# A change to a kernel

A Trainium2 kernel in Tile for eight cores. Each change is traced through the code before it is run; then its result is given, and at the end why.

## The inputs

From the reference program:

~~~python
kernel_name = 'mk_macaron_d2_jaxref_r8_523bbe'
~~~

The reference program's inputs, by name, type and shape, before any split over the cores:

~~~text
L0_attn_x: bfloat16 [2, 1024, 256]
L0_attn_w_qkv: bfloat16 [768, 256]
L0_attn_w_proj: bfloat16 [256, 256]
L0_ffn_w_fc: bfloat16 [640, 256]
L0_ffn_w_proj: bfloat16 [256, 640]
L1_attn_wq: bfloat16 [256, 256]
L1_attn_wk: bfloat16 [256, 64]
L1_attn_wv: bfloat16 [256, 64]
L1_attn_wo: bfloat16 [256, 256]
L1_ffn_w1: bfloat16 [1024, 256]
L1_ffn_b1: bfloat16 [1024]
L1_ffn_w2: bfloat16 [256, 1024]
L1_ffn_b2: bfloat16 [256]
~~~

## The kernel

This version passes the check below.

~~~python
import concourse.bass as bass
from concourse import mybir
F32 = mybir.dt.float32
BF = mybir.dt.bfloat16
I32 = mybir.dt.int32
ALU = mybir.AluOpType
ACT = mybir.ActivationFunctionType
AX = mybir.AxisListType
def input_shard_spec():
    return {}
def kernel(tc, ins, outs):
    nc = tc.nc
    out = outs[0]
    with (
        tc.sbuf_pool(name="const", bufs=1) as cpool,
        tc.sbuf_pool(name="work", bufs=2) as wpool,
    ):
        Kernel(tc, nc, ins, out, cpool, wpool).run()
def steps(gens, order):
    for k in order.split():
        next(gens[k], None)
class Kernel:
    def __init__(self, tc, nc, ins, out, cpool, wpool):
        self.tc, self.nc, self.ins, self.out = tc, nc, ins, out
        self.c, self.w = cpool, wpool
    def ct(self, shape, dt, name):
        return self.c.tile(shape, dt, name=name)
    def wt(self, shape, dt, name, bufs=2):
        return self.w.tile(shape, dt, name=name, tag=name, bufs=bufs)
    def big(self, shape, dt=F32):
        return self.pp.tile(shape, dt, name="big", tag="big", bufs=2)
    def s1(self, shape, dt=F32):
        return self.pp.tile(shape, dt, name="s1", tag="s1", bufs=4)
    def st(self, shape, dt=F32):
        return self.pp.tile(shape, dt, name="st", tag="st", bufs=self.stb)
    def pv(self, shape, dt=F32):
        return self.pp.tile(shape, dt, name="pv", tag="pv", bufs=1)
    def misc(self, shape, dt=F32):
        return self.st(shape, dt)
    def run(self):
        self.loads()
        x4 = {}
        with self.tc.psum_pool(name="psum", bufs=1) as self.pp:
            self.stb, self.two = 3, True
            self.front(x4)
        for t in range(2):
            self.exchange(t)
        with self.tc.psum_pool(name="psum1", bufs=1) as self.pp:
            self.stb, self.two = 3, False
            with self.tc.manual_schedule(engines={mybir.EngineType.PE, mybir.EngineType.DVE, mybir.EngineType.Activation}):
                self.attn1(x4)
    def front(self, x4):
        nc = self.nc
        E = mybir.EngineType
        xa, xb = {}, {}
        yT = self.ct([128, 2, 16, 2, 8], BF, "yT")
        with self.tc.manual_schedule(engines={E.PE, E.DVE, E.Activation, E.Pool}):
            g = {
                "x": self.ffn0(self.x2[0], xb, 0, True), "y": self.ffn0(self.x2[1], xb, 1, True),
                "p": self.prep_ffn1(),
            }
            self.startup(xa, g)
            g.update({"a": self.attn0(0, xa, yT), "b": self.attn0(1, xa, yT), "d": self.dummies()})
            steps(g, "a b a b a b a b a b x y a b a b x y p a b a b x y a b a b a b a b p a b a b a b x y d a b x y p")
            nc.scalar.activation(out=self.warm[:], in_=self.last_e, func=ACT.Gelu)
            g.update({"m": self.mid(0, yT, xb, x4), "n": self.mid(1, yT, xb, x4)})
            steps(g, "m n m n m n m n m n m n p m n p m n m n m n m n p p p p m n m n m m n n m n m n m n m n d m n m n m n m n")
            for k in g.values():
                for _ in k:
                    pass
            nc.scalar.activation(out=self.warm[:], in_=self.last_r, func=ACT.Exp)
    def mid(self, t, yT, xb, x4):
        x2 = yield from self.l0_proj(t, yT, xb)
        r = {}
        yield from self.ffn0(x2, r, 0)
        x = yield from self.ffn1(r[0], f"x4_{t}")
        x4[t] = x
        self.x4done.append(t)
        yield from self.kv_send(t, x)
    def dummies(self):
        while len(self.x4done) < 2:
            src = self.wqkvT
            ps = self.pv([128, 512])
            for _ in range(6):
                self.nc.tensor.matmul(ps[:], lhsT=self.ident[:], rhs=src[:, 0, 0:512], start=True, stop=True)
            yield 0
    def startup(self, xa, g):
        nc = self.nc
        self.x4done = []
        self.consts_a()
        s1 = self.abs_sum(self.wfc, "fc", False)
        s2 = self.abs_sum(self.wpr, "pr", False)
        self.consts_b()
        self.alloc_l1()
        self.wfcT = self.ct([128, 2, 640], BF, "wfcT")
        self.wprT = self.ct([128, 5, 256], BF, "wprT")
        self.wqkvT = self.ct([128, 2, 768], BF, "wqkvT")
        self.wqrep = self.ct([128, 2, 16, 8, 16], BF, "wqrep")
        f = [self.ffn0(self.x1[t], xa, t) for t in range(2)]
        am1, thr1 = self.thresholds(s1, 640 * 256, 1e-5, 0.7, "fc")
        am2, thr2 = self.thresholds(s2, 640 * 256, 1e-5, 0.7, "pr")
        self.ternary(self.wfc[:].rearrange("p a b -> p (a b)"), thr1)
        for kt in range(2):
            self.transpose_kt(self.wfc, self.wfcT, [kt], self.st([128, 1, 640], BF))
        steps({"f": f[0], "h": f[1]}, "f h f h f h")
        tern_pr = self.ternary_steps(self.wpr[:].rearrange("p a b -> p (a b)"), thr2)
        next(tern_pr)
        steps(g, "p p")
        next(f[0])
        next(f[1])
        for _ in tern_pr:
            pass
        self.c0 = self.ct([128, 1], F32, "c0")
        nc.vector.tensor_scalar(out=self.c0[:], in0=am1[:], scalar1=am1[:, 0:1], scalar2=0.5, op0=ALU.mult, op1=ALU.mult)
        nc.vector.tensor_scalar(out=self.c0[:], in0=self.c0[:], scalar1=am2[:, 0:1], scalar2=None, op0=ALU.mult)
        next(f[0])
        self.transpose_kt(self.wpr, self.wprT, [0, 1, 2], self.st([128, 3, 256], BF))
        self.transpose_kt(self.wpr, self.wprT, [3, 4], self.pv([128, 2, 256], BF))
        steps(g, "p p")
        next(f[1])
        steps(g, "x y x y x y")
        next(f[0])
        for kt in range(2):
            self.transpose_kt(self.wqkv, self.wqkvT, [kt], self.st([128, 1, 768], BF))
        next(f[1])
        next(f[0])
        next(f[1])
        for kt in range(2):
            nc.vector.tensor_copy(
                out=self.wqrep[:, kt],
                in_=self.wqkvT[:, kt, 0:256].rearrange("p (i d) -> p i d", d=16).unsqueeze(2).broadcast_to([128, 16, 8, 16]),
            )
        next(f[0])
        next(f[1])
        steps(g, "p p p p")
    def loads(self):
        nc = self.nc
        ins = {k: (a[:, :, :] if len(a.shape) == 3 else a[:, :] if len(a.shape) == 2 else a[:]) for k, a in self.ins.items()}
        x = ins["L0_attn_x"]
        def load(eng, name, key, shape, n=None):
            t = self.ct(shape, BF, name)
            src = ins[key] if n is None else ins[key].rearrange("(n p) d -> p n d", p=128)
            eng.dma_start(out=t[:], in_=src)
            return t
        sy, sc, g = nc.sync, nc.scalar, nc.gpsimd
        self.wfc = load(sy, "wfc", "L0_ffn_w_fc", [128, 5, 256], 5)
        self.wpr = load(sc, "wpr", "L0_ffn_w_proj", [128, 2, 640], 2)
        self.warm = self.ct([128, 1], F32, "warm")
        nc.vector.memset(self.warm[:], 0.0)
        nc.scalar.activation(out=self.warm[:], in_=self.warm[:], func=ACT.Exp)
        pid = sy.partition_id()
        b, cc = pid // 4, pid % 4
        xf = x.flatten_outer_dims()
        x1 = self.ct([128, 2, 256], BF, "x1")
        sy.dma_start(out=x1[:], in_=xf[bass.ds(pid * 256, 256), :].rearrange("(t p) d -> p t d", p=128))
        self.wqkv = load(sy, "wqkv", "L0_attn_w_qkv", [128, 6, 256], 6)
        xv = x.rearrange("b (i c t) d -> b c i t d", c=4, t=16)
        x2 = self.ct([128, 2, 256], BF, "x2")
        for t in range(2):
            src = xv[bass.ds(b, 1), bass.ds(cc, 1), t * 8 : (t + 1) * 8]
            sy.dma_start(out=x2[:, t, :], in_=src[0, 0])
        self.x1 = [x1[:, t, :] for t in range(2)]
        self.x2 = [x2[:, t, :] for t in range(2)]
        self.w1 = load(sy, "w1", "L1_ffn_w1", [128, 8, 256], 8)
        self.w2 = load(sy, "w2", "L1_ffn_w2", [128, 2, 1024], 2)
        self.wp0 = load(sy, "wp0", "L0_attn_w_proj", [128, 2, 256], 2)
        self.b1 = self.ct([128, 1024], BF, "b1")
        self.b2 = self.ct([128, 256], BF, "b2")
        nc.vector.memset(self.b1[:], 0.0)
        nc.vector.memset(self.b2[:], 0.0)
        sy.dma_start(out=self.b1[0:1, :], in_=ins["L1_ffn_b1"].unsqueeze(0))
        sy.dma_start(out=self.b2[0:1, :], in_=ins["L1_ffn_b2"].unsqueeze(0))
        self.wq = load(sy, "wq", "L1_attn_wq", [128, 2, 256], 2)
        self.wk = load(sy, "wk", "L1_attn_wk", [128, 2, 64], 2)
        self.wv = load(sy, "wv", "L1_attn_wv", [128, 2, 64], 2)
        self.wo = self.ct([64, 4, 256], BF, "wo")
        wov = ins["L1_attn_wo"].rearrange("(j h d) e -> h j d e", h=4, d=8)
        for h in range(4):
            sy.dma_start(out=self.wo[:, h, :], in_=wov[h])
    def iota(self, name, shape, pat, base=0, cm=0, dt=F32):
        return self._iota(name, shape, pat, base, cm, dt)
    def eq(self, name, shape, pat, col, dt=BF):
        r = self.iota(name + "_r", shape, pat)
        o = self.ct(shape, dt, name)
        self.nc.vector.tensor_scalar(out=o[:], in0=r[:], scalar1=col[:, 0:1], scalar2=None, op0=ALU.is_equal)
        return o
    def eqp(self, name, shape, pat, col, dt=BF):
        r = self.iota(name + "_r", shape, pat)
        o = self.ct(shape, dt, name)
        self.nc.gpsimd.tensor_scalar(out=o[:], in0=r[:], scalar1=col[:, 0:1], scalar2=None, op0=ALU.is_equal)
        return o
    def consts_a(self):
        v, g = self.nc.vector, self.nc.gpsimd
        self.pf = self.iota("pf", [128, 1], [[0, 1]], 0, 1)
        self.ident = self.eq("ident", [128, 128], [[1, 128]], self.pf)
        self.onesf = self.ct([128, 128], F32, "onesf")
        g.memset(self.onesf[:], 1.0)
        self.nhalf = self.ct([128, 1], F32, "nhalf")
        g.memset(self.nhalf[:], -0.5)
        pi = self.iota("pi", [128, 1], [[0, 1]], 0, 1, I32)
        def icol(name, s1, op0, s2=None, op1=None):
            a = self.ct([128, 1], I32, name + "_i")
            if op1 is None:
                v.tensor_scalar(out=a[:], in0=pi[:], scalar1=s1, scalar2=None, op0=op0)
            else:
                v.tensor_scalar(out=a[:], in0=pi[:], scalar1=s1, scalar2=s2, op0=op0, op1=op1)
            f = self.ct([128, 1], F32, name)
            v.tensor_copy(out=f[:], in_=a[:])
            return f
        self.ic = {}
        self.ic['p15'] = icol("p15", 15, ALU.bitwise_and)
        self.ic['pd16'] = icol("pd16", 4, ALU.logical_shift_right)
        self.ic['p31'] = icol("p31", 31, ALU.bitwise_and)
        self.ic['p24'] = icol("p24", 24, ALU.bitwise_and)
        self.ic['p16s'] = icol("p16s", 16, ALU.bitwise_and, 2, ALU.logical_shift_left)
    def consts_b(self):
        nc = self.nc
        v = g = nc.gpsimd
        p15 = self.ic['p15']
        pd16 = self.ic['pd16']
        self.maskA = self.eqp("maskA", [128, 256], [[1, 16], [0, 16]], p15)
        self.maskU = self.eqp("maskU", [128, 128], [[1, 8], [0, 16]], pd16)
        self.onesblk = self.eqp("onesblk", [128, 8], [[1, 8]], pd16)
        self.maskAf = self.eqp("maskAf", [128, 16], [[1, 16]], p15, F32)
        self.maskUf = self.eqp("maskUf", [128, 8], [[1, 8]], pd16, F32)
        self.p15 = p15
        p31 = self.ic['p31']
        p24 = self.ic['p24']
        p16s = self.ic['p16s']
        tq = self.ct([128, 1], F32, "tq")
        v.tensor_tensor(out=tq[:], in0=p15[:], in1=p16s[:], op=ALU.add)
        self.iq = self.eqp("iq", [128, 128], [[0, 4], [1, 32]], p31)
        def colmask(name, val):
            o = self.ct([128, 1], F32, name)
            v.tensor_scalar(out=o[:], in0=p24[:], scalar1=float(val), scalar2=None, op0=ALU.is_equal)
            return o
        self.mlK, self.mlQ, self.onesK = colmask("mlK", 8), colmask("mlQ", 16), colmask("onesK", 24)
        self.tq = tq
        self.wr = self.iota("wr", [128, 224], [[16, 7], [64, 2], [1, 16]], -48)
        self.ones1 = self.ct([128, 128], BF, "ones1")
        g.memset(self.ones1[:], 1.0)
    def consts_c(self):
        v = self.nc.vector
        pidv = v.partition_id()
        cc = pidv % 4
        self.negm = self.ct([128, 128], BF, "negm")
        v.tensor_scalar(out=self.negm[:], in0=self.wr[:, bass.ds(96 - cc * 32, 128)], scalar1=self.tq[:, 0:1], scalar2=-1e30, op0=ALU.is_gt, op1=ALU.mult)
        self.slot = (pidv // 4) * 4
    def _iota(self, name, shape, pat, base, cm, dt):
        t = self.ct(shape, dt, name)
        kw = {} if dt == I32 else {"allow_small_or_imprecise_dtypes": True}
        self.nc.gpsimd.iota(t[:], pattern=pat, base=base, channel_multiplier=cm, **kw)
        return t
    def abs_sum(self, w, name, on_act):
        nc = self.nc
        flat = w[:].rearrange("p a b -> p (a b)")
        s = self.ct([128, 2], F32, name + "_s")
        hf = flat.shape[1] // 2
        nc.vector.tensor_reduce(out=s[:, 0:1], in_=flat[:, 0:hf], axis=AX.X, op=ALU.add, apply_absolute_value=True)
        junk = self.wt([128, 640], BF, "junk", 1)
        nc.scalar.activation(out=junk[:, :hf], in_=flat[:, hf:], func=ACT.Abs, accum_out=s[:, 1:2])
        nc.vector.tensor_reduce(out=s[:, 0:1], in_=s[:], axis=AX.X, op=ALU.add)
        return s
    def abs_sum_act(self, w, name):
        flat = w[:].rearrange("p a b -> p (a b)")
        s = self.ct([128, 4], F32, name + "_s")
        for i in range(4):
            junk = self.wt([128, 640], BF, "junk", 1)
            self.nc.scalar.activation(out=junk[:, :512], in_=flat[:, i * 512 : (i + 1) * 512], func=ACT.Abs, accum_out=s[:, i : i + 1])
            yield 0
        return s
    def thresholds(self, s, n, eps, k, name):
        nc = self.nc
        ps = self.st([128, 1])
        nc.tensor.matmul(ps[:], lhsT=self.onesf[:], rhs=s[:, 0:1], start=True, stop=True)
        am = self.ct([128, 1], F32, name + "_am")
        nc.vector.tensor_scalar(out=am[:], in0=ps[:], scalar1=1.0 / n, scalar2=eps, op0=ALU.mult, op1=ALU.max)
        thr = self.ct([128, 2], F32, name + "_thr")
        nc.vector.tensor_scalar(out=thr[:, 0:1], in0=am[:], scalar1=k, scalar2=None, op0=ALU.mult)
        nc.vector.tensor_scalar(out=thr[:, 1:2], in0=am[:], scalar1=-k, scalar2=None, op0=ALU.mult)
        return am, thr
    def ternary(self, w, thr, on_pool=False):
        for _ in self.ternary_steps(w, thr, on_pool):
            pass
    def ternary_steps(self, w, thr, on_pool=False):
        nc = self.nc
        n = w.shape[1]
        a = self.wt([128, 1280], BF, "tern_a", 2)
        b = self.wt([128, 1280], BF, "tern_b", 2)
        nc.vector.tensor_scalar(out=a[:, :n], in0=w, scalar1=thr[:, 0:1], scalar2=None, op0=ALU.is_gt)
        yield 0
        nc.vector.tensor_scalar(out=b[:, :n], in0=w, scalar1=thr[:, 1:2], scalar2=None, op0=ALU.is_lt)
        (nc.gpsimd if on_pool else nc.vector).tensor_tensor(out=w, in0=a[:, :n], in1=b[:, :n], op=ALU.subtract)
    def transpose_kt(self, w, o, kts, ps):
        nc = self.nc
        A = w.shape[1]
        for k, kt in enumerate(kts):
            for a in range(A):
                nc.tensor.transpose(ps[:, k, a * 128 : (a + 1) * 128], w[:, a, kt * 128 : (kt + 1) * 128], self.ident[:])
        nc.scalar.copy(out=o[:, kts[0] : kts[-1] + 1, :], in_=ps[:])
    def prep_ffn1(self):
        self.wp0T = self.ct([128, 2, 256], BF, "wp0T")
        self.w1T = self.ct([128, 2, 1024], BF, "w1T")
        self.w2T = self.ct([128, 8, 256], BF, "w2T")
        w1f, w2f = self.w1[:].rearrange("p a b -> p (a b)"), self.w2[:].rearrange("p a b -> p (a b)")
        s1 = yield from self.abs_sum_act(self.w1, "w1")
        s2 = yield from self.abs_sum_act(self.w2, "w2")
        for s in (s1, s2):
            self.nc.vector.tensor_reduce(out=s[:, 0:1], in_=s[:], axis=AX.X, op=ALU.add)
        am1, thr1 = self.thresholds(s1, 1024 * 256, 1e-8, 0.5, "w1")
        am2, thr2 = self.thresholds(s2, 1024 * 256, 1e-8, 0.5, "w2")
        yield 0
        self.transpose_kt(self.wp0, self.wp0T, [0, 1], self.pv([128, 2, 256], BF))
        yield 0
        for i in range(2):
            self.ternary(w1f[:, i * 1024 : (i + 1) * 1024], thr1, True)
        self.prep_l1attn()
        yield 0
        for i in range(2):
            self.ternary(w2f[:, i * 1024 : (i + 1) * 1024], thr2)
            yield 0
        for kt in range(2):
            self.transpose_kt(self.w1, self.w1T, [kt], self.pv([128, 1, 1024], BF))
            yield 0
        for q in range(2):
            self.transpose_kt(self.w2, self.w2T, [4 * q + k for k in range(4)], self.pv([128, 4, 256], BF))
            yield 0
    def prep_l1attn(self):
        nc = self.nc
        self.consts_c()
        for kt in range(2):
            for grp in range(2):
                src = self.wq[:, kt, grp * 128 : (grp + 1) * 128].rearrange("p (j h d) -> p h j d", j=4, h=4)
                srk = self.wk[:, kt, grp * 32 : (grp + 1) * 32].rearrange("p (j d) -> p j d", j=4)
                for rep in range(3):
                    nc.gpsimd.tensor_copy(out=self.wqA[:, kt, grp, :, :, rep * 8 : rep * 8 + 8], in_=src)
                    nc.gpsimd.tensor_copy(out=self.wkA[:, kt, grp, :, rep * 8 : rep * 8 + 8], in_=srk)
        nc.gpsimd.tensor_copy(out=self.wvP[:], in_=self.wv[:].rearrange("p k (j d) -> p k d j", d=8))
    def alloc_l1(self):
        g = self.nc.gpsimd
        self.wqA = self.ct([128, 2, 2, 4, 4, 32], BF, "wqA")
        self.wkA = self.ct([128, 2, 2, 4, 32], BF, "wkA")
        g.memset(self.wqA[:], 0.0)
        g.memset(self.wkA[:], 0.0)
        self.wvP = self.ct([128, 2, 8, 8], BF, "wvP")
        self.KT = self.ct([128, 2, 8, 128], BF, "KT")
        self.V = self.ct([128, 8, 8, 32], BF, "V")
        g.memset(self.V[:], 0.0)
        g.memset(self.V[:, :, :, 8:9], 1.0)
        self.Qt = [self.ct([128, 2, 512], BF, f"Qt{t}") for t in range(2)]
        self.KV = [self.ct([128, 3, 128], BF, f"KV{t}") for t in range(2)]
        self.KVall = [self.ct([128, 8, 384], BF, f"KVall{t}") for t in range(2)]
        self.Mst = [self.ct([128, 4, 128], BF, f"Mst{i}") for i in range(4)]
        for m in self.Mst:
            g.memset(m[:], 0.0)
        for t in range(2):
            g.memset(self.KV[t][64:128, 2, :], 0.0)
    def stats(self, x):
        nc = self.nc
        st = self.wt([128, 6], F32, "bnst", 6)
        nc.vector.bn_stats(out=st[:], in_=x)
        mv = self.wt([128, 2], F32, "bnmv", 6)
        nc.vector.bn_aggr(out=mv[:], in_=st[:])
        return mv
    def rstd(self, mv, name="rs"):
        nc = self.nc
        rs = self.wt([128, 1], F32, name, 4)
        ve = self.wt([128, 1], F32, name + "_v", 4)
        nc.vector.tensor_scalar(out=ve[:], in0=mv[:, 1:2], scalar1=1e-5, scalar2=None, op0=ALU.add)
        nc.gpsimd.tensor_tensor(out=rs[:], in0=ve[:], in1=self.nhalf[:], op=ALU.pow)
        return rs
    def tr2(self, xn, copy=None):
        nc = self.nc
        ps = self.st([128, 2, 128], BF)
        for kt in range(2):
            nc.tensor.transpose(ps[:, kt, :], xn[:, kt * 128 : (kt + 1) * 128], self.ident[:])
        xnT = self.wt([128, 2, 128], BF, "xnT", 4)
        (copy or nc.vector.tensor_copy)(out=xnT[:], in_=ps[:])
        return xnT
    def ln(self, x, gap=False):
        nc = self.nc
        mv = yield from self.stats_steps(x)
        rs = self.rstd(mv)
        if gap:
            yield 1
        xn = self.wt([128, 256], BF, "xn", 4)
        nc.vector.tensor_scalar(out=xn[:], in0=x, scalar1=mv[:, 0:1], scalar2=rs[:, 0:1], op0=ALU.subtract, op1=ALU.mult)
        return xn
    def stats_steps(self, x):
        nc = self.nc
        st = self.wt([128, 6], F32, "bnst", 6)
        nc.vector.bn_stats(out=st[:], in_=x)
        yield 0
        mv = self.wt([128, 2], F32, "bnmv", 6)
        nc.vector.bn_aggr(out=mv[:], in_=st[:])
        yield 0
        return mv
    def center(self, x):
        mv = yield from self.stats_steps(x)
        xn = self.wt([128, 256], BF, "xn", 4)
        self.nc.vector.tensor_scalar(out=xn[:], in0=x, scalar1=mv[:, 0:1], scalar2=None, op0=ALU.subtract)
        return xn, mv
    def inv_var(self, mv, scale):
        nc = self.nc
        r2 = self.wt([128, 1], F32, "r2", 6)
        nc.vector.tensor_scalar(out=r2[:], in0=mv[:, 1:2], scalar1=1e-5, scalar2=None, op0=ALU.add)
        nc.vector.reciprocal(out=r2[:], in_=r2[:])
        nc.vector.tensor_scalar(out=r2[:], in0=r2[:], scalar1=scale, scalar2=None, op0=ALU.mult)
        return r2
    def ffn0(self, x, res, key, side=False):
        nc = self.nc
        xn, mv = yield from self.center(x)
        yield 0
        xnT = self.tr2(xn, nc.scalar.copy if side else None)
        yield 0
        h = self.big([128, 5, 128])
        for n in range(5):
            for kt in range(2):
                nc.tensor.matmul(h[:, n, :], lhsT=self.wfcT[:, kt, n * 128 : (n + 1) * 128], rhs=xnT[:, kt, :], start=kt == 0, stop=kt == 1)
        r = self.wt([128, 5, 128], BF, "ffr")
        nc.scalar.activation(out=r[:], in_=h[:], func=ACT.Relu)
        yield 0
        r2 = self.wt([128, 5, 128], BF, "ffr2")
        if side:
            nc.scalar.activation(out=r2[:], in_=r[:], func=ACT.Square)
        else:
            nc.vector.tensor_tensor(out=r2[:], in0=r[:], in1=r[:], op=ALU.mult)
        sc = self.inv_var(mv, self.c0[:, 0:1])
        yield 0
        y = self.st([128, 256])
        for n in range(5):
            nc.tensor.matmul(y[:], lhsT=r2[:, n, :], rhs=self.wprT[:, n, :], start=n == 0, stop=n == 4)
        yield 0
        xo = self.wt([128, 256], F32, "xres", 6)
        nc.vector.scalar_tensor_tensor(out=xo[:], in0=y[:], scalar=sc[:, 0:1], in1=x, op0=ALU.mult, op1=ALU.add)
        res[key] = xo[:]
        yield 0
    def ffn1(self, x, name):
        xn = yield from self.ln(x)
        h = self.ffn1_bias()
        yield 0
        xnT = self.tr2(xn)
        yield 0
        return (yield from self.ffn1_core(x, xnT, h, name, F32, 0))
    def ffn1_bias(self):
        if self.two:
            t = self.big([128, 8, 128])
            h = [t[:, 0:4], t[:, 4:8]]
        else:
            h = [self.s1([128, 4, 128])[:] for _ in range(2)]
        for n in range(8):
            self.nc.tensor.matmul(h[n // 4][:, n % 4, :], lhsT=self.b1[:, n * 128 : (n + 1) * 128], rhs=self.ones1[:], start=n % 4 == 0, stop=False, skip_group_check=True)
        return h
    def ffn1_core(self, x, xnT, h, name, odt, gap):
        nc = self.nc
        r = self.wt([128, 8, 128], BF, "f1r")
        for hf in range(2):
            for n in range(hf * 4, hf * 4 + 4):
                for kt in range(2):
                    nc.tensor.matmul(h[hf][:, n % 4, :], lhsT=self.w1T[:, kt, n * 128 : (n + 1) * 128], rhs=xnT[:, kt, :], start=False, stop=kt == 1, skip_group_check=True)
            nc.scalar.activation(out=r[:, hf * 4 : hf * 4 + 4, :], in_=h[hf], func=ACT.Gelu)
            self.last_r = r[:, 7, 0:1]
            yield gap
        y = self.st([128, 256])
        nc.tensor.matmul(y[:], lhsT=self.ones1[:], rhs=self.b2[:], start=True, stop=False)
        for n in range(8):
            nc.tensor.matmul(y[:], lhsT=r[:, n, :], rhs=self.w2T[:, n, :], start=False, stop=n == 7)
        xo = self.ct([128, 256], odt, name)
        nc.vector.scalar_tensor_tensor(out=xo[:], in0=y[:], scalar=0.5, in1=x, op0=ALU.mult, op1=ALU.add)
        yield gap
        return xo[:]
    def attn0(self, t, xa, yT):
        nc = self.nc
        xn, mv = yield from self.center(xa[t])
        yield 0
        xnT = self.tr2(xn)
        yield 0
        W = self.wqkvT
        kv = self.st([128, 512])
        kps, vps = kv[:, 0:256].rearrange("p (a b) -> p a b", a=2), kv[:, 256:512]
        for jt in range(2):
            for kt in range(2):
                nc.tensor.matmul(kps[:, jt, :], lhsT=W[:, kt, 256 + jt * 128 : 256 + (jt + 1) * 128], rhs=xnT[:, kt, :], start=kt == 0, stop=kt == 1)
        for kt in range(2):
            nc.tensor.matmul(vps, lhsT=xnT[:, kt, :], rhs=W[:, kt, 512:768], start=kt == 0, stop=kt == 1)
        KTt = self.wt([128, 2, 128], BF, "a0k")
        nc.scalar.copy(out=KTt[:], in_=kps)
        Vt = self.wt([128, 16, 16], BF, "a0v")
        nc.scalar.copy(out=Vt[:].rearrange("p a b -> p (a b)"), in_=vps)
        yield 0
        Vx = self.wt([128, 16, 16, 16], BF, "a0vx")
        mA = self.maskA[:].rearrange("p (a d) -> p a d", a=16)
        def vx(eng, a0, a1):
            eng.tensor_tensor(
                out=Vx[:, :, a0:a1, :],
                in0=Vt[:].unsqueeze(2).broadcast_to([128, 16, a1 - a0, 16]),
                in1=mA[:, a0:a1, :].unsqueeze(1).broadcast_to([128, 16, a1 - a0, 16]), op=ALU.mult,
            )
        Q = self.wt([128, 16, 128], BF, "a0q")
        for half in range(2):
            qps = self.big([128, 8, 128])
            for i8 in range(8):
                i = half * 8 + i8
                for kt in range(2):
                    lhs = self.wqrep[:, kt, i].rearrange("p j d -> p (j d)")
                    nc.tensor.matmul(qps[:, i8, :], lhsT=lhs, rhs=xnT[:, kt, :], start=kt == 0, stop=kt == 1)
            nc.scalar.copy(out=Q[:, half * 8 : (half + 1) * 8, :], in_=qps[:])
            vx(*((nc.gpsimd, 8, 13) if half == 0 else (nc.vector, 0, 4)))
            yield 0
        sps = self.st([128, 16, 16])
        for half in range(2):
            for jt in range(2):
                pr = self.wt([128, 8, 128], BF, "a0p", 4)
                nc.vector.tensor_tensor(
                    out=pr[:],
                    in0=Q[:, half * 8 : (half + 1) * 8, :],
                    in1=KTt[:, jt, :].unsqueeze(1).broadcast_to([128, 8, 128]),
                    op=ALU.mult,
                )
                for i8 in range(8):
                    nc.tensor.matmul(sps[:, half * 8 + i8, jt * 8 : (jt + 1) * 8], lhsT=pr[:, i8, :], rhs=self.onesblk[:], start=True, stop=True)
            yield 0
            if half == 0:
                for a in range(13, 16):
                    nc.scalar.activation(out=Vx[:, :, a, :], in_=Vt[:], func=ACT.Copy, scale=self.maskAf[:, a : a + 1])
                rs = self.rstd(mv, "rs0")
                r2q = self.inv_var(mv, 0.25)
                yield 0
        vx(nc.vector, 4, 8)
        m = self.wt([128, 16], F32, "a0m")
        nc.vector.tensor_reduce(out=m[:], in_=sps[:], axis=AX.X, op=ALU.max)
        yield 0
        s = self.wt([128, 16, 16], F32, "a0s")
        nc.vector.tensor_tensor(out=s[:], in0=sps[:], in1=m[:].unsqueeze(2).broadcast_to([128, 16, 16]), op=ALU.subtract)
        yield 0
        e = self.wt([128, 16, 16], F32, "a0e")
        nc.scalar.activation(out=e[:], in_=s[:], func=ACT.Exp, scale=r2q[:, 0:1])
        self.last_e = e[:, 0, 0:1]
        yield 0
        l = self.wt([128, 16], F32, "a0l")
        nc.vector.tensor_reduce(out=l[:], in_=e[:], axis=AX.X, op=ALU.add)
        yield 0
        nc.vector.reciprocal(out=l[:], in_=l[:])
        nc.vector.tensor_scalar(out=l[:], in0=l[:], scalar1=rs[:, 0:1], scalar2=None, op0=ALU.mult)
        P = self.wt([128, 16, 16], BF, "a0P")
        nc.vector.tensor_tensor(out=P[:].rearrange("p j i -> p i j"), in0=e[:], in1=l[:].unsqueeze(2).broadcast_to([128, 16, 16]), op=ALU.mult)
        yield 0
        R = self.wt([128, 16, 8, 16], BF, "a0R")
        for u in (6, 7):
            nc.scalar.activation(out=R[:, :, u, :], in_=P[:], func=ACT.Copy, scale=self.maskUf[:, u : u + 1])
        nc.vector.tensor_tensor(
            out=R[:, :, 0:6, :],
            in0=P[:].unsqueeze(2).broadcast_to([128, 16, 6, 16]),
            in1=self.maskU[:].rearrange("p (u i) -> p u i", u=8)[:, 0:6].unsqueeze(1).broadcast_to([128, 16, 6, 16]),
            op=ALU.mult,
        )
        yield 0
        ops = self.st([128, 2, 8, 16])
        for half in range(2):
            for j in range(16):
                nc.tensor.matmul(
                    ops[:, half].rearrange("p u i -> p (u i)"),
                    lhsT=Vx[:, j, half * 8 : (half + 1) * 8, :].rearrange("p a d -> p (a d)"),
                    rhs=R[:, j].rearrange("p u i -> p (u i)"),
                    start=j == 0,
                    stop=j == 15,
                )
        for half in range(2):
            nc.scalar.copy(out=yT[:, half, :, t, :], in_=ops[:, half].rearrange("p u i -> p i u"))
        yield 0
    def l0_proj(self, t, yT, xb):
        nc = self.nc
        z = self.st([128, 256])
        for half in range(2):
            nc.tensor.matmul(
                z[:],
                lhsT=yT[:, half, t * 8 : (t + 1) * 8].rearrange("p i a b -> p (i a b)"),
                rhs=self.wp0T[:, half, :],
                start=half == 0,
                stop=half == 1,
            )
        xo = self.wt([128, 256], F32, "xres", 6)
        nc.vector.tensor_tensor(out=xo[:], in0=z[:], in1=xb[t], op=ALU.add)
        yield 0
        return xo[:]
    def kv_send(self, t, x):
        nc, tc = self.nc, self.tc
        xn = yield from self.ln(x)
        yield 0
        xnT = self.tr2(xn)
        yield 0
        kps = self.st([128, 3, 128])
        for grp in range(2):
            for kt in range(2):
                nc.tensor.matmul(kps[:, grp, :], lhsT=self.wkA[:, kt, grp].rearrange("p j r -> p (j r)"), rhs=xnT[:, kt, :], start=kt == 0, stop=kt == 1)
        for kt in range(2):
            nc.tensor.matmul(kps[0:64, 2, :], lhsT=self.wvP[:, kt].rearrange("p d j -> p (d j)"), rhs=xnT[:, kt, :], start=kt == 0, stop=kt == 1)
        KV = self.KV[t]
        ak = self.wt([128, 2, 128], BF, "ak")
        nc.scalar.activation(out=ak[:], in_=kps[:, 0:2, :], func=ACT.Copy, scale=self.mlK[:, 0:1])
        nc.vector.scalar_tensor_tensor(out=KV[:, 0:2, :], in0=kps[:, 0:2, :], scalar=self.onesK[:, 0:1], in1=ak[:], op0=ALU.add, op1=ALU.subtract)
        nc.scalar.copy(out=KV[0:64, 2, :], in_=kps[0:64, 2, :])
        yield 0
        for grp in range(2):
            qps = self.st([128, 4, 128])
            for h in range(4):
                for kt in range(2):
                    nc.tensor.matmul(qps[:, h, :], lhsT=self.wqA[:, kt, grp, h].rearrange("p j r -> p (j r)"), rhs=xnT[:, kt, :], start=kt == 0, stop=kt == 1)
            aq = self.wt([128, 4, 128], BF, "aq")
            nc.scalar.activation(out=aq[:], in_=qps[:], func=ACT.Copy, scale=self.mlQ[:, 0:1])
            nc.vector.tensor_tensor(
                out=self.Qt[t][:, grp].rearrange("p (g h q) -> p h g q", g=4, h=4),
                in0=qps[:].rearrange("p h (g q) -> p h g q", g=4),
                in1=aq[:].rearrange("p h (g q) -> p h g q", g=4),
                op=ALU.subtract,
            )
            yield 0
    def exchange(self, t):
        tc = self.tc
        ev, KV = self.KVall[t], self.KV[t]
        mine = KV[:].rearrange("p a b -> p (a b)")
        with tc.collective(replica_groups=[list(range(8))], shared_outs=[ev[:]], sems=1) as cc:
            (recv,) = cc.sems
            inc = cc.remote_dma_broadcast_einops(ev[:], mine, remote_sem=recv, repeat="R p f -> S p R f")
            cc.wait_inc(recv, inc, acquire=[ev[:]])
    def kv_recv(self, t):
        nc = self.nc
        ev = self.KVall[t]
        for s in range(2):
            nc.vector.tensor_copy(
                out=self.KT[:, s, t * 4 : (t + 1) * 4, :].rearrange("p g (c q) -> p g c q", c=4),
                in_=ev[:, bass.ds(self.slot, 4), s * 128 : (s + 1) * 128].rearrange("p c (g q) -> p g c q", g=4),
            )
        VT = self.wt([64, 4, 128], BF, "VT")
        nc.vector.tensor_copy(
            out=VT[:].rearrange("p g (c q) -> p g c q", c=4),
            in_=ev[0:64, bass.ds(self.slot, 4), 256:384].rearrange("p c (g q) -> p g c q", g=4),
        )
        return VT
    def v_tr(self, t, VT):
        nc = self.nc
        vps = self.st([128, 4, 64], BF)
        for g in range(4):
            nc.tensor.transpose(vps[:, g, :], VT[:, g, :], self.ident[0:64, 0:64])
        nc.vector.tensor_copy(
            out=self.V[:, t * 4 : (t + 1) * 4, :, 0:8],
            in_=vps[:].rearrange("p g (d j) -> p g j d", j=8),
        )
    def s_items(self, t, grp, gs):
        nc = self.nc
        KT, Qt, Mst = self.KT[:, grp], self.Qt[t][:, grp], self.Mst[2 * t + grp]
        g0 = 4 * t
        items = []
        def mm(S, g, j, lo, hi):
            r = slice(32 * j, 32 * j + 32)
            last = 128 * (g0 + g + 1)
            diag = hi == last
            nc.tensor.matmul(S[:, 0 : hi - lo], lhsT=Qt[r, g * 128 : (g + 1) * 128], rhs=KT[r].rearrange("p a b -> p (a b)")[:, lo:hi], start=True, stop=not diag)
            return diag
        def mm_mask(S, j, n):
            r = slice(32 * j, 32 * j + 32)
            nc.tensor.matmul(S[:, n - 128 : n], lhsT=self.iq[r, :], rhs=self.negm[r, :], start=False, stop=True)
        def mcols(g):
            return Mst[:, g, :].rearrange("p (j r) -> p j r", r=32)[:, :, 24]
        def tile(g, js, lo, hi, dst):
            def fn():
                n = hi - lo
                Ss = [self.s1([128, 512]) for _ in js]
                ds = [mm(S, g, j, lo, hi) for S, j in zip(Ss, js)]
                for S, j, d in zip(Ss, js, ds):
                    if d:
                        mm_mask(S, j, n)
                for k, S in enumerate(Ss):
                    nc.vector.tensor_reduce(out=dst[:, k : k + 1], in_=S[:, 0:n], axis=AX.X, op=ALU.max, negate=True)
            items.append((len(js) * (hi - lo) * 1.04e-3 + 0.07, fn))
        if t == 0:
            for g in gs:
                n = 128 * (g + 1)
                for jp in range(2):
                    tile(g, [2 * jp, 2 * jp + 1], 0, n, mcols(g)[:, 2 * jp : 2 * jp + 2])
        else:
            for g in gs:
                mt = self.wt([128, 2, 4], F32, "mt", 4)
                n = 128 * (g0 + g + 1)
                for ch, (lo, hi) in enumerate(((0, 512), (512, n))):
                    for jp in range(2):
                        tile(g, [2 * jp, 2 * jp + 1], lo, hi, mt[:, ch, 2 * jp : 2 * jp + 2])
                c, f = items[-1]
                def comb(f=f, mt=mt, g=g):
                    f()
                    nc.vector.tensor_tensor(out=mcols(g), in0=mt[:, 0, :], in1=mt[:, 1, :], op=ALU.min)
                items[-1] = (c + 0.07, comb)
        return items
    def q_item(self, t, grp, gs):
        nc = self.nc
        Mst, Qt = self.Mst[2 * t + grp], self.Qt[t][:, grp]
        n, c0 = 128 * len(gs), 128 * gs[0]
        mps = self.st([128, n])
        nc.tensor.matmul(mps[:], lhsT=self.ident[:], rhs=Qt[:, c0 : c0 + n], start=True, stop=False)
        for k, g in enumerate(gs):
            nc.tensor.matmul(mps[:, k * 128 : (k + 1) * 128], lhsT=Mst[:, g, :], rhs=self.ident[:], start=False, stop=k == len(gs) - 1)
        Qa = self.wt([128, 256], BF, "Qa", 4)
        nc.scalar.copy(out=Qa[:, 0:n], in_=mps[:])
        return Qa
    def e_quads(self, t, grp, gs):
        kbs = list(range(4 * t + gs[-1] + 1))
        w = 4 // len(gs)
        return [kbs[i : i + w] for i in range(0, len(kbs), w)]
    def e_item(self, t, grp, gs, pack, j, Qa, other=False):
        nc = self.nc
        KT = self.KT[:, grp]
        g0 = 4 * t
        r = slice(32 * j, 32 * j + 32)
        S = (self.s1 if other else self.st)([128, 512])
        off, spans = 0, []
        for kb in pack:
            k0 = min(k for k, g in enumerate(gs) if g0 + g >= kb)
            c0 = 128 * k0
            n = 128 * len(gs) - c0
            diag = kb == g0 + gs[k0]
            nc.tensor.matmul(S[:, off : off + n], lhsT=KT[r, kb, :], rhs=Qa[r, c0 : c0 + n], start=True, stop=not diag)
            if diag:
                nc.tensor.matmul(S[:, off : off + 128], lhsT=self.negm[r, :], rhs=self.iq[r, :], start=False, stop=True)
            spans.append((kb, c0, off, n))
            off += n
        P = self.wt([128, 512], BF, "P", 14)
        nc.scalar.activation(out=P[:, 0:off], in_=S[:, 0:off], func=ACT.Exp, scale=8.0 ** -0.5)
        return P, spans
    def pv_quad(self, YL, grp, gs, Ps, first, last):
        nc = self.nc
        nsp = len(Ps[0][1])
        for k in range(nsp):
            for j in range(4):
                P, spans = Ps[j]
                kb, c0, off, n = spans[k]
                nc.tensor.matmul(
                    YL[32 * j : 32 * j + 32, gs[0] * 128 + c0 : gs[0] * 128 + c0 + n],
                    lhsT=self.V[:, kb, grp * 4 + j, :], rhs=P[:, off : off + n],
                    start=first and k == 0, stop=last and k == nsp - 1, skip_group_check=True,
                )
    def attn1(self, x):
        nc = self.nc
        phases = [(0, grp, gs) for grp in range(2) for gs in ((0, 1), (2, 3))]
        phases += [(1, 0, (g,)) for g in range(4)] + [(1, 1, (g,)) for g in (3, 2, 1, 0)]
        left = {(t, grp): sum(p[:2] == (t, grp) for p in phases) for t in range(2) for grp in range(2)}
        S = []
        for i, p in enumerate(phases):
            its = self.s_items(*p)
            S += [(i, f, k == len(its) - 1) for k, (c, f) in enumerate(its)]
        E = []
        for i, p in enumerate(phases):
            packs = self.e_quads(*p)
            for k, pk in enumerate(packs):
                for h in range(2):
                    E.append((i, pk, h, k == 0, k == len(packs) - 1))
        Qas, YL, yn, quad = {}, {}, {}, {}
        delayed, held = [], []
        cnt = 0
        def later(n, fn):
            delayed.append((cnt + n, fn))
        def pv(p, Ps, firstq, lastq):
            t, grp, gs = p
            key = (t, grp)
            first = key not in YL
            if first:
                YL[key] = self.pv([128, 512])
            self.pv_quad(YL[key], grp, gs, Ps, first, lastq)
            left[key] -= lastq
            if left[key] == 0:
                ys = self.wt([128, 512], BF, "ys", 2)
                nc.scalar.copy(out=ys[:], in_=YL[key][:])
                later(1, lambda: norm(key, ys))
        def norm(key, ys):
            t, grp = key
            yq = self.st([128, 4, 4, 32], BF)
            for g in range(4):
                nc.tensor.transpose(yq[:, g].rearrange("p j r -> p (j r)"), ys[:, g * 128 : (g + 1) * 128], self.ident[:])
            rl = self.wt([128, 4, 4], F32, "rl", 2)
            nc.vector.reciprocal(out=rl[:], in_=yq[:, :, :, 8])
            if grp == 0:
                yn[t] = self.wt([128, 4, 2, 32], BF, "yn", 2)
            nc.vector.tensor_tensor(
                out=yn[t][:, :, grp, :].rearrange("p g (j d) -> p g j d", d=8),
                in0=yq[:, :, :, 0:8], in1=rl[:].unsqueeze(3).broadcast_to([128, 4, 4, 8]), op=ALU.mult,
            )
            if grp == 1:
                fs = self.finish_steps(t, x[t], yn[t])
                if t == 1:
                    self.last = fs
                else:
                    later(1, lambda: runstep(fs))
        def runstep(fs):
            n = next(fs, None)
            if n == "last":
                held.append(fs)
            elif n is not None:
                later(max(n, 1), lambda: runstep(fs))
        def pump(force=False):
            while True:
                due = [d for d in delayed if force or d[0] <= cnt]
                if not due:
                    return
                d = due[0]
                delayed.remove(d)
                d[1]()
        def qfn(i):
            qa = self.q_item(*phases[i])
            later(1, lambda: Qas.__setitem__(i, qa))
        VTs = {}
        def recv(t):
            VTs[t] = self.kv_recv(t)
            later(2, lambda: self.v_tr(t, VTs[t]))
        si = ei = 0
        recv(0)
        while si < len(S) or ei < len(E):
            jp = None
            if si < len(S):
                i, f, last = S[si]
                if phases[i][0] == 1 and 1 not in VTs:
                    recv(1)
                f()
                si += 1
                if last:
                    later(2, lambda i=i: qfn(i))
            if ei < len(E) and E[ei][0] in Qas:
                i, pk, h, fq, lq = E[ei]
                ei += 1
                p = phases[i]
                ps = quad.setdefault((i, pk[0]), {})
                js = [2, 3] if h == 0 else [0, 1]
                rest = len(E) - ei
                for k, j in enumerate(js):
                    ps[j] = self.e_item(p[0], p[1], p[2], pk, j, Qas[i], k == 1 and si == len(S) and rest >= 4)
                if rest in (3, 1):
                    next(held[0])
                if h == 1:
                    later(2, lambda p=p, q=[ps[j] for j in range(4)], fq=fq, lq=lq: pv(p, q, fq, lq))
            cnt += 1
            pump()
        while any(left.values()):
            cnt += 1
            pump()
        assert len(delayed) == 1
        next(held[0])
        delayed.pop()[1]()
        g = {"A": held[0], "B": self.last}
        steps(g, "A B B B B B A B B B A B B B B")
    def finish_steps(self, t, x, Y):
        nc = self.nc
        yps = self.st([64, 4, 128], BF)
        for g in range(4):
            nc.tensor.transpose(yps[:, g, :], Y[:, g].rearrange("p a b -> p (a b)"), self.ident[:])
        yt = self.wt([64, 4, 4, 32], BF, "yt")
        nc.vector.tensor_copy(out=yt[:].rearrange("p h g q -> p g h q"), in_=yps[:].rearrange("p g (h q) -> p g h q", h=4))
        yield 3
        z = self.st([128, 256])
        for h in range(4):
            nc.tensor.matmul(z[:], lhsT=yt[:, h].rearrange("p g q -> p (g q)"), rhs=self.wo[:, h, :], start=h == 0, stop=h == 3)
        xo = self.ct([128, 256], F32, f"x5_{t}")
        nc.vector.tensor_tensor(out=xo[:], in0=z[:], in1=x, op=ALU.add)
        x = xo[:]
        yield 1
        xn = yield from self.ln(x, True)
        yield 1
        if t == 0:
            xnT = self.tr2(xn)
            yield "last"
        h = self.ffn1_bias()
        yield 1
        if t == 1:
            xnT = self.tr2(xn)
            yield 1
        r = self.wt([128, 8, 128], BF, "f1r")
        def gelu(hf):
            nc.scalar.activation(out=r[:, hf * 4 : hf * 4 + 4, :], in_=h[hf], func=ACT.Gelu)
        for hf in range(2):
            for n in range(hf * 4, hf * 4 + 4):
                for kt in range(2):
                    nc.tensor.matmul(h[hf][:, n % 4, :], lhsT=self.w1T[:, kt, n * 128 : (n + 1) * 128], rhs=xnT[:, kt, :], start=False, stop=kt == 1, skip_group_check=True)
            if t == 1:
                gelu(hf)
            yield 1
        if t == 0:
            gelu(0)
            gelu(1)
            yield 1
        y = self.st([128, 256])
        nc.tensor.matmul(y[:], lhsT=self.ones1[:], rhs=self.b2[:], start=True, stop=False)
        for n in range(8):
            nc.tensor.matmul(y[:], lhsT=r[:, n, :], rhs=self.w2T[:, n, :], start=False, stop=n == 7)
        if t == 0:
            yield 1
        xo = self.ct([128, 256], BF, f"x6_{t}")
        nc.vector.scalar_tensor_tensor(out=xo[:], in0=y[:], scalar=0.5, in1=x, op0=ALU.mult, op1=ALU.add)
        self.emit_out(t, xo[:])
        yield 1
    def emit_out(self, t, x):
        nc, tc = self.nc, self.tc
        ev = nc.dram_tensor(f"gather{t}", [8, 128, 256], BF)[:, :, :]
        with tc.collective(replica_groups=[list(range(8))], shared_outs=[ev], sems=1) as cc:
            (recv,) = cc.sems
            inc = cc.remote_dma_broadcast_einops(ev, x, remote_sem=recv, repeat="R p f -> S R p f")
            cc.wait_inc(recv, inc, acquire=[ev])
        ov = self.out[:, :, :].rearrange("b (i c t) d -> b i c (t d)", c=4, t=16)
        src = ev.rearrange("(b c) (i t) d -> b i c (t d)", c=4, t=16)
        for b, eng in enumerate((nc.sync, nc.scalar) if t else (nc.sync, nc.sync)):
            eng.dma_start(out=ov[b, t * 8 : (t + 1) * 8], in_=src[b])
~~~

## The check

Each version is built for the chip and then run in the instruction-level simulator with its race detector on. The run must end, and the outputs must be finite and agree with the reference within bounds. A version can fail by a data race, a semaphore race, a deadlock, NaN or inf, wrong values, a read of memory that it has not written, or a refusal by the build. The simulator fills memory that was never written with NaN and refuses most reads of bytes that still belong to an earlier tile. Tile gives a tile its slot at its first write; tiles of one tag take their slots in the order in which the code first writes them, while other ready work may be reordered; a deadlock over slots is found when the kernel is built.

## Change 1, to the kernel above

~~~diff
--- before.py
+++ after.py
@@ -896,12 +896,12 @@
         yield 1
     def emit_out(self, t, x):
         nc, tc = self.nc, self.tc
-        ev = nc.dram_tensor(f"gather{t}", [8, 128, 256], BF)[:, :, :]
+        ev = nc.dram_tensor(f"gather{t}", [8, 8, 4096], BF)[:, :, :]
         with tc.collective(replica_groups=[list(range(8))], shared_outs=[ev], sems=1) as cc:
             (recv,) = cc.sems
-            inc = cc.remote_dma_broadcast_einops(ev, x, remote_sem=recv, repeat="R p f -> S R p f")
+            inc = cc.remote_dma_broadcast_einops(ev, x, remote_sem=recv, repeat="R (i t) f -> S i R (t f)", sizes={"t": 16})
             cc.wait_inc(recv, inc, acquire=[ev])
-        ov = self.out[:, :, :].rearrange("b (i c t) d -> b i c (t d)", c=4, t=16)
-        src = ev.rearrange("(b c) (i t) d -> b i c (t d)", c=4, t=16)
+        ov = self.out[:, :, :].rearrange("b (i c t) d -> i b (c t d)", c=4, t=16)
+        src = ev.rearrange("i (b c) x -> i b (c x)", b=2)
         for b, eng in enumerate((nc.sync, nc.scalar) if t else (nc.sync, nc.sync)):
-            eng.dma_start(out=ov[b, t * 8 : (t + 1) * 8], in_=src[b])
+            eng.dma_start(out=ov[t * 8 : (t + 1) * 8, b], in_=src[:, b])
~~~

### Trace

1. The diff, in order.
 - `ev` goes from DRAM `[8, 128, 256]` to DRAM `[8, 8, 4096]`, BF, under the same name `gather{t}`.
 - The broadcast pattern goes from `"R p f -> S R p f"` to `"R (i t) f -> S i R (t f)"`, with `sizes={"t": 16}`. It touches `ev`, `x` and the semaphore `recv`.
 - `ov` and `src` get new views, and the two `dma_start` calls index them with `b` second. No SBUF tile, pool tag or PSUM bank changes.

2. Space. 8·128·256 = 262,144 elements; 8·8·4096 = 262,144 elements. Both are 512 KiB of DRAM. No on-chip size moves.

3. What does a local row mean? `x` is `xo[:]`, `[128, 256]`, whose tokens descend from `x2`, loaded by `src[0, 0]` of `xv[bass.ds(b, 1), bass.ds(cc, 1), t * 8 : (t + 1) * 8]`. That source is `[8, 16, 256]` as (i, t, d) filling 128 partitions, so partition p = 16·i + t. The pattern's `(i t)` with t = 16 gives i = 8 and the same split.

4. Where does each rank write? Rank R puts partition 16i+t, column f, at `ev[i, R, 256·t + f]`, flat 32768·i + 4096·R + 256·t + f.
 - R = 0, i = 0: flat 0 to 4095.
 - R = 3, i = 4: 143360 to 147455.
 - R = 7, i = 7: 258048 to 262143, the last element.
 For a fixed i the eight ranks occupy eight disjoint 4096-element runs, so their union is the whole buffer. No byte is written twice, and none is left unwritten. The ranks' runs now interleave; is that an overlap? Only their bounding ranges cross, while the bytes do not.

5. Is the SBUF side legal? The Trainium skill's DMA page warns that an SBUF pattern whose non-leading dim steps whole partitions is mis-addressed. Could `(i t)` become such a pattern? The source AP handed over is still `x`, `[128, 256]`, one partition step. Destination rows need the three dims (8, 16, 256) with strides 32768, 256, 1, which do not merge to 128 rows, since 16·256 = 4096 is not 32768. The `x2` load pairs exactly these shapes, a 3-D DRAM side against a 2-D SBUF side. Whether the helper leaves the source at 128 rows or splits it is not in the printed code, nor is its acceptance of `sizes` or of a pattern without `p`. That remains a build risk and no fault can be shown.

6. Semaphore. `inc = cc.remote_dma_broadcast_einops(...)` still supplies the count for `cc.wait_inc(recv, inc, acquire=[ev])`. If the finer split alters the number of increments, the returned `inc` feeds the wait. Each call of `emit_out` has its own `recv` and its own `gather{t}`, so t = 0 and t = 1 do not share counts. The wait with `acquire=[ev]` stands before both reading DMAs.

7. The output view. `out` is `[2, 1024, 256]`, with 1024 = 16·4·16. `i b (c t d)` has strides 16384 for i, 262144 for b, and c, t, d at 4096, 256, 1, which merge into a run of 16384. `ov` is `[16, 2, 16384]`. For t = 0 the slice is i 0..7, for t = 1 it is 8..15; each gives `[8, 16384]`.

8. The source view. `i (b c) x -> i b (c x)` with b = 2 gives c = 4; strides 32768, 16384, then 4096 and 1 merging to 16384. `src[:, b]` is `[8, 16384]`, equal to the destination shape.
 First element check: b = 0, i = 0, offset 0 reads rank 0, t = 0, and lands at token 0.
 Middle: b = 1, i = 5, offset 2·4096 + 3·256 reads rank 6, local row 83; with t = 1 it lands at token 13·64 + 2·16 + 3 = 867. Rank 6 has b = 1, cc = 2, and its tile 1 row 83 was loaded from i = 13, c = 2, t = 3, which is token 867.
 Last: b = 1, i = 7, offset 16383 reads rank 7 row 127 and lands at token 1023, column 255. All agree.

9. DMA limits and ordering. Runs are 32 KiB, below the 64 KiB row named in the DMA page, and eight rows are nowhere near 65,535 descriptors. The slowest dim is 8 both before and after, so at most eight engines are used, which is a speed matter. The four writes to `out` are disjoint in b or in i, so the sync and scalar queues need no order between them.

10. Weighing. The index map is a consistent permutation and coverage is complete. The riskiest new access is the broadcast into interleaved `ev[i, R, :]` runs; `cc.wait_inc(recv, inc, acquire=[ev])` closes it for the readers. A refusal by the helper over the split partition dim is the main remaining doubt. The forecast is that the version passes.

Verdict before the run: it passes the check (chance of passing: 69 in 100).

### Result

The version passed the check.

## Why change 1 passed

A near version read memory that it had not written, or went out of bounds:

~~~text
concourse.bass_interp.WorkerFailure: Worker process crashed during simulation: 1 (exit code 1), 3 (exit code 1), 4 (exit code 1), 5 (exit code 1), 6 (exit code 1), 7 (exit code 1), 8 (exit code 1)
Worker 1 raised ValueError: a0vx_2709: access pattern [[32768, 8], [1, 16384]] at element offset 0, with 2-byte elements, spans bytes [0, 32768) of each partition, counted from the tensor's first byte there, but the tensor's bytes there are [0, 8192). On trn2 a run past the end does not wrap into the next partition: it lands on whatever is allocated after the tensor in the same one. Keep the access inside the tensor, or allocate one tensor that covers the whole range
[cut]
~~~

From that version to this one:

~~~diff
--- before.py
+++ after.py
@@ -897,11 +897,11 @@
     def emit_out(self, t, x):
         nc, tc = self.nc, self.tc
-        ev = self.wt([128, 16, 16, 16], BF, "a0vx")[0:64].rearrange("p a b d -> p a (b d)")
+        ev = nc.dram_tensor(f"gather{t}", [8, 8, 4096], BF)[:, :, :]
         with tc.collective(replica_groups=[list(range(8))], shared_outs=[ev], sems=1) as cc:
             (recv,) = cc.sems
-            inc = cc.remote_dma_broadcast_einops(ev, x, remote_sem=recv, repeat="R (i t) f -> S (i R) t f", sizes={"t": 16})
+            inc = cc.remote_dma_broadcast_einops(ev, x, remote_sem=recv, repeat="R (i t) f -> S i R (t f)", sizes={"t": 16})
             cc.wait_inc(recv, inc, acquire=[ev])
-        ov = self.out[:, :, :].rearrange("b (i c t) d -> b i c (t d)", c=4, t=16)
-        src = ev.rearrange("(i b c) t d -> b i c (t d)", b=2, c=4)
+        ov = self.out[:, :, :].rearrange("b (i c t) d -> i b (c t d)", c=4, t=16)
+        src = ev.rearrange("i (b c) x -> i b (c x)", b=2)
         for b, eng in enumerate((nc.sync, nc.scalar) if t else (nc.sync, nc.sync)):
-            eng.dma_start(out=ov[b, t * 8 : (t + 1) * 8], in_=src[b])
+            eng.dma_start(out=ov[t * 8 : (t + 1) * 8, b], in_=src[:, b])
~~~

The place where it could most easily have broken is the read-back, `src = ev.rearrange("i (b c) x -> i b (c x)", b=2)`. `src[:, b]` takes eight runs of 16384 elements, 32768 elements apart. This is safe because `ev = nc.dram_tensor(f"gather{t}", [8, 8, 4096], BF)[:, :, :]` lies in DRAM, where four ranks of 4096 elements follow one another.

The near version kept `ev` in an `a0vx` tile and split its partitions in `"(i b c) t d -> b i c (t d)"`. There c is part of the partition dim. Its message names the same pattern, `[[32768, 8], [1, 16384]]`, and the bytes [0, 32768) against a row of 16·16·16·2 = 8192. The rule comes from the message, and the SBUF and DMA pages of the Trainium skill agree: a run past the row's end does not wrap into the next partition.

The rest holds too. Rank R fills `ev[i, R, 256·t + f]`, so all 262,144 elements are written once. `cc.wait_inc(recv, inc, acquire=[ev])` holds no engine, but it makes this core's later reads of `ev` wait for the announced count. `ov` uses the same i, b, c, t order as `src`.

The trace in hindsight. Steps 4, 7 and 8 decided it: the recount gives 143360 for rank 3, i = 4, and 258048 to 262143 for the last run, and token 13·64 + 2·16 + 3 = 867. Step 5 left three things open because the helper is not printed: whether it keeps the source at 128 rows or splits it, and whether it accepts `sizes` and a pattern without `p`. The run settles that it builds and gives right values in the simulator; the chip was not run. Step 6 rested on the returned `inc` matching the real count, which the pass bears out.

To carry over. When a gather buffer's layout or memory changes, write out the merged [step, count] pattern of its read-back: a run over several ranks is sound in contiguous DRAM, but in SBUF it must end inside the partition's row.
